# A change to a kernel

A Trainium2 kernel in raw Bass. Each change is traced through the code before it is run; then its result is given, and at the end why.

## The inputs

The reference program's inputs, by name, type and shape:

~~~text
r_bottom_output: float32 [512, 128]
ids: int32 [512, 26]
tbl_0: float32 [1250, 128]
tbl_1: float32 [1250, 128]
tbl_2: float32 [1250, 128]
tbl_3: float32 [1250, 128]
tbl_4: float32 [1000, 128]
tbl_5: float32 [1250, 128]
tbl_6: float32 [1000, 128]
tbl_7: float32 [125000, 128]
tbl_8: float32 [1000, 128]
tbl_9: float32 [1250, 128]
tbl_10: float32 [1250, 128]
tbl_11: float32 [1000, 128]
tbl_12: float32 [12500, 128]
tbl_13: float32 [12500, 128]
tbl_14: float32 [1000, 128]
tbl_15: float32 [1000, 128]
tbl_16: float32 [1000, 128]
tbl_17: float32 [1000, 128]
tbl_18: float32 [1000, 128]
tbl_19: float32 [1000, 128]
tbl_20: float32 [1250, 128]
tbl_21: float32 [12500, 128]
tbl_22: float32 [1250, 128]
tbl_23: float32 [1000, 128]
tbl_24: float32 [1000, 128]
tbl_25: float32 [1000, 128]
W_top1: float32 [479, 512]
b_top1: float32 [512]
W_top2: float32 [512, 256]
b_top2: float32 [256]
W_top3: float32 [256, 1]
~~~

## The kernel

This version passes the check below.

~~~python
from contextlib import ExitStack
import concourse.bass as bass
from concourse import mybir
P = 128
B = 512
D = 128
FIELDS = 26
FEATS = FIELDS + 1
TILES = B // P
QUAD = 32
QUADS = P // QUAD
ONEHOT = [4, 6, 8, 11, 14, 15, 16, 17, 18, 19, 23]
GATHERED = [f for f in range(FIELDS) if f not in ONEHOT]
NH = len(ONEHOT)
NG = len(GATHERED)
LOOKED = 1 + NH
FEATURE_OF_SLOT = [0] + [1 + f for f in ONEHOT + GATHERED]
ROWS = 1000
OH_P = 125
OH_J = ROWS // OH_P
WHOLE = OH_P // 16 * 16
HALF = OH_J * D // 2
DELTAS = FEATS // 2
PAIRS = FEATS * DELTAS
ZCH = 3
PAIR_CHUNKS = [[0], [1, 2]]
ZI = FEATS // ZCH
ZK = ZI * DELTAS
H1 = 512
H2 = 256
N1 = H1 // P
GROUP_SIZES = [4, 4, 4, 3]
GROUPS = [list(range(sum(GROUP_SIZES[:g]), sum(GROUP_SIZES[:g + 1]))) for g in range(len(GROUP_SIZES))]
HALVES = 2
PER_BANK = QUAD // HALVES
PIECES = 4
PER_PIECE = QUAD // PIECES
WEIGHT_LOADS = 6
N2 = H2 // P
RAW_BUFS = 3
SPLIT_BUFS = 3
EMB_BUFS = 3
WARM_UP = 10
SPREAD_BANKS = 4
ALU = mybir.AluOpType
ACT = mybir.ActivationFunctionType
F32 = mybir.dt.float32
F16 = mybir.dt.float16
F32R = mybir.dt.float32r
I32 = mybir.dt.int32
U32 = mybir.dt.uint32
def work_order():
    steps = [("warm", 0)] + [("bcast", n) for n in range(SPREAD_BANKS)] + \
        [("ids", 0), ("onehot", 0), ("prepare", 0), ("ids", 1), ("prepare", 1), ("ids", 2), ("ids", 3)]
    spread = {0: [4, 5], 1: [6, 7], 2: [8, 9], 3: [10]}
    between = {0: [("bottom", 0), ("bottom_out", 0)], 1: [("turn", 0, 0)], 3: [("turn", 0, 1)], 5: [("turn", 0, 2)],
               6: [("turn", 0, 3)], 8: [("turn", 1, 0)], 9: [("turn", 1, 1)], 10: [("turn", 1, 2)]}
    for n in range(NH):
        steps.append(("product", n))
        steps += [("bcast", later) for later in spread.get(n, [])]
        if n + 1 < NH:
            steps.append(("onehot", n + 1))
        if n + 2 < NH:
            steps.append(("prepare", n + 2))
        steps.append(("product_out", n))
        steps += [("ids", later) for later in spread.get(n, [])]
        steps += between.get(n, [])
    return steps + [
        ("base", 0, 0), ("gram", 0, 0), ("turn", 1, 3), ("gram", 0, 1), ("base", 0, 1), ("gram", 0, 2), ("turn", 2, 0),
        ("gram", 0, 3), ("relayout", 0), ("pack", 0),
        ("turn", 2, 1), ("gram", 1, 0), ("pairs", 0, 0), ("gram", 1, 1), ("pairs", 0, 1), ("layer1", 0, 0),
        ("gram", 1, 2), ("layer1", 0, 1), ("gram", 1, 3), ("relayout", 1), ("pack", 1),
        ("layer2", 0), ("sum", 0), ("turn", 2, 2), ("base", 1, 0), ("base", 1, 1), ("turn", 2, 3),
        ("gram", 2, 0), ("pairs", 1, 0), ("dot", 0), ("pairs", 1, 1), ("gram", 2, 1), ("layer1", 1, 0),
        ("gram", 2, 2), ("layer1", 1, 1), ("gram", 2, 3), ("relayout", 2), ("pack", 2),
        ("layer2", 1), ("sum", 1), ("turn", 3, 0), ("turn", 3, 1), ("base", 2, 0), ("base", 2, 1),
        ("pairs", 2, 0), ("pairs", 2, 1), ("dot", 1), ("base", 3, 0), ("turn", 3, 2),
        ("layer1", 2, 0), ("layer1", 2, 1), ("base", 3, 1), ("turn", 3, 3),
        ("gram", 3, 0), ("gram", 3, 1), ("layer2", 2), ("sum", 2), ("gram", 3, 2), ("gram", 3, 3),
        ("relayout", 3), ("pack", 3), ("dot", 2), ("pairs", 3, 0), ("pairs", 3, 1),
        ("layer1", 3, 0), ("layer1", 3, 1), ("layer2", 3), ("sum", 3), ("dot", 3)]
def dlrm_tower(nc, x, out):
    with ExitStack() as ctx:
        def sb(name, shape, dt=F32):
            return ctx.enter_context(nc.sbuf_tensor(name, shape, dt))
        def sem(name):
            return ctx.enter_context(nc.semaphore(name))
        idx = sb("idx", [P, TILES, FIELDS], I32)
        ids_int = sb("ids_int", [NH, B], I32)
        ids_row = sb("ids_row", [NH, B], F16)
        pick = sb("pick", [NH, NH], F16)
        ids_rel = sb("ids_rel", [P, NH, B], F16)
        emb = sb("emb", [P, EMB_BUFS, NG, D])
        bottom = sb("bottom", [P, TILES, D])
        bottom_t = sb("bottom_t", [D, B])
        feat = sb("feat", [D, B, QUAD])
        table = sb("table", [P, RAW_BUFS, OH_J * D])
        table_hi = sb("table_hi", [P, SPLIT_BUFS, OH_J * D], F32R)
        table_lo = sb("table_lo", [P, SPLIT_BUFS, OH_J * D], F32R)
        onehot = sb("onehot", [P, OH_J, B], F32R)
        minus_row = sb("minus_row", [P, 1])
        row_copy = sb("row_copy", [P, 1])
        ident = sb("ident", [P, P])
        z = sb("z", [P, FEATS + DELTAS, QUAD])
        pairs = sb("pairs", [P, ZCH, ZI, DELTAS])
        z_t = sb("z_t", [P, ZCH * P])
        w1 = sb("w1", [P, ZCH + 1, H1])
        w2 = sb("w2", [P, N1, H2])
        w3 = sb("w3", [P, N2])
        b1 = sb("b1", [P, N1])
        b2 = sb("b2", [P, N2])
        h1 = sb("h1", [P, N1, P])
        h2 = sb("h2", [P, N2, P])
        y = sb("y", [1, B])
        turn = ctx.enter_context(nc.psum_tensor("turn", [P, 2, 512], F32))
        gps = ctx.enter_context(nc.psum_tensor("gps", [P, 2, 2, 512], F32))
        mps = ctx.enter_context(nc.psum_tensor("mps", [P, 2, 512], F32))
        idx_in = [sem(f"idx_in{i}") for i in range(2)]
        bottom_in = sem("bottom_in")
        ids_in = sem("ids_in")
        ids_row_ready = sem("ids_row_ready")
        pick_ready = sem("pick_ready")
        ids_spread = sem("ids_spread")
        table_in = [sem(f"table_in{i}") for i in range(RAW_BUFS)]
        w_in = sem("w_in")
        gathered = [[sem(f"gathered{t}_{g}") for g in range(len(GROUPS))] for t in range(TILES)]
        minus_row_ready = sem("minus_row_ready")
        ident_zero = sem("ident_zero")
        ident_ready = sem("ident_ready")
        pad_zero = sem("pad_zero")
        bottom_turned = sem("bottom_turned")
        ids_ready = sem("ids_ready")
        hi_first_half = sem("hi_first_half")
        hi_ready = sem("hi_ready")
        lo_first_half = sem("lo_first_half")
        lo_ready = sem("lo_ready")
        onehot_ready = sem("onehot_ready")
        onehot_used = sem("onehot_used")
        product_done = sem("product_done")
        product_out = sem("product_out")
        turned = sem("turned")
        turn_free = [sem(f"turn_free{i}") for i in range(2)]
        gram_done = sem("gram_done")
        z_ready = sem("z_ready")
        z_all_ready = sem("z_all_ready")
        pairs_act = sem("pairs_act")
        pairs_dve = sem("pairs_dve")
        z_turned = sem("z_turned")
        l1_done = sem("l1_done")
        h1_act = sem("h1_act")
        h1_dve = sem("h1_dve")
        l2_done = sem("l2_done")
        h2_act = sem("h2_act")
        h2_dve = sem("h2_dve")
        dot_done = sem("dot_done")
        out_done = sem("out_done")
        steps = work_order()
        turn_use = {step: u for u, step in enumerate(s for s in steps if s[0] in ("bottom", "turn", "pairs", "dot"))}
        turn_count = {step: n + 1 for n, step in enumerate(s for s in steps if s[0] == "turn")}
        def groups_until(t):
            return max(n for step, n in turn_count.items() if step[1] == t)
        def mlp_bank(t, bank):
            return gps[:, (t + 1) % 2, bank, :] if t == TILES - 1 else mps[:, bank, :]
        def turn_bank(step):
            return turn_use[step] % 2
        def spread_bank(n):
            return (mps[:, 0, :], mps[:, 1, :], gps[:, 0, 1, :], gps[:, 1, 1, :])[n % SPREAD_BANKS]
        def gram_rows(t, rows):
            return gps[:, t % 2, :, :].rearrange("p h (r g) -> p g h r", g=QUAD)[:, 0:rows]
        def zdiag(c):
            whole = z[:, :, :]
            return bass.AP(tensor=whole.tensor, offset=whole.offset + ZI * c * (QUAD + 1) + QUAD,
                           ap=[list(whole.ap[0]), [QUAD + 1, ZI], [QUAD, DELTAS]])
        block = ctx.enter_context(nc.Block())
        @block.sync
        def _(sp):
            def buffer_free(n):
                if n >= RAW_BUFS:
                    sp.wait_ge(lo_ready, n - RAW_BUFS + 1)
            sp.dma_start(idx[:, 0, :], x["ids"][0:P, :]).then_inc(idx_in[0], 16)
            for n in range(NH):
                buffer_free(n)
                src = x[f"tbl_{ONEHOT[n]}"].rearrange("(p j) d -> p (j d)", j=OH_J)
                sp.dma_start(table[0:WHOLE, n % RAW_BUFS, :], src[0:WHOLE]).then_inc(table_in[n % RAW_BUFS], 16)
                sp.dma_start(table[WHOLE:OH_P, n % RAW_BUFS, :], src[WHOLE:OH_P]
                             ).then_inc(table_in[n % RAW_BUFS], 16)
                if n == 1:
                    sp.dma_start(bottom[:, :, :], x["r_bottom_output"].rearrange("(t p) d -> p t d", p=P)
                                 ).then_inc(bottom_in, 16)
                    sp.dma_start(idx[:, 1:TILES, :], x["ids"][P:B, :].rearrange("(t p) f -> p t f", p=P)
                                 ).then_inc(idx_in[1], 16)
                if n == NH - 4:
                    sp.dma_start(w1[0:ZK, 0:ZCH, :], x["W1_pairs"].rearrange("(c k) n -> k c n", k=ZK)
                                 ).then_inc(w_in, 16)
                if n == NH - 3:
                    sp.dma_start(w1[:, ZCH, :], x["W1_bottom"]).then_inc(w_in, 16)
                    sp.dma_start(w2[:, :, :], x["W_top2"].rearrange("(c k) n -> k c n", k=P)).then_inc(w_in, 16)
            sp.dma_start(w3[:, :], x["W3_cols"]).then_inc(w_in, 16)
            sp.dma_start(b1[:, :], x["b1_cols"]).then_inc(w_in, 16)
            sp.dma_start(b2[:, :], x["b2_cols"]).then_inc(w_in, 16)
            for bank in range(2):
                sp.wait_ge(turn_free[bank], sum(u % 2 == bank for u in turn_use.values()))
            sp.dma_start(out.rearrange("b o -> o b"), y[:, :]).then_inc(out_done, 16)
            sp.wait_ge(out_done, 16)
        @block.gpsimd
        def _(pool):
            nc.gpsimd.iota(minus_row[:, :], [[1, 1]], base=0, channel_multiplier=-OH_J,
                           allow_small_or_imprecise_dtypes=True).then_inc(minus_row_ready, 1)
            nc.gpsimd.memset(ident[:, :], 0.0).then_inc(ident_zero, 1)
            pool.wait_ge(ident_zero, 1)
            nc.gpsimd.affine_select(out=ident[:, :], in_=ident[:, :], compare_op=ALU.not_equal, fill=1.0, base=0,
                                    pattern=[[-1, P]], channel_multiplier=1).then_inc(ident_ready, 1)
            for t in range(TILES):
                if t < 2:
                    pool.wait_ge(idx_in[t], 16)
                for g, members in enumerate(GROUPS):
                    if t >= EMB_BUFS:
                        pool.wait_ge(turned, turn_count[("turn", t - EMB_BUFS, g)])
                    for m in members:
                        f = GATHERED[m]
                        nc.gpsimd.indirect_dma_start(
                            emb[:, t % EMB_BUFS, m, :], None, x[f"tbl_{f}"],
                            bass.IndirectOffsetOnAxis(ap=idx[:, t, f:f + 1].bitcast(U32), axis=0),
                        ).then_inc(gathered[t][g], 16)
        @block.scalar
        def _(act):
            act.dma_start(ids_int[:, :], x["ids_by_slot"]).then_inc(ids_in, 16)
            act.wait_ge(minus_row_ready, 1)
            nc.scalar.activation(row_copy[:, :], minus_row[:, :], ACT.Identity)
            act.wait_ge(ident_ready, 1)
            nc.scalar.copy(pick[:, :], ident[0:NH, 0:NH]).then_inc(pick_ready, 1)
            for step in steps:
                kind, t = step[:2]
                if kind == "bottom_out":
                    act.wait_ge(bottom_turned, 1)
                    nc.scalar.copy(bottom_t[:, :].rearrange("d (t s r) -> d t s r", s=QUADS, r=QUAD),
                                   turn[:, 0, :].rearrange("d (t r s) -> d t s r", s=QUADS, r=QUAD))
                    nc.scalar.copy(feat[:, :, 0], turn[:, 0, :]).then_inc(turn_free[0], 1)
                elif kind == "ids":
                    act.wait_ge(ids_spread, t + 1)
                    nc.scalar.activation(ids_rel[:, t, :], spread_bank(t), ACT.Identity,
                                         bias=minus_row[:, 0:1]).then_inc(ids_ready, 1)
                elif kind == "prepare":
                    act.wait_ge(table_in[t % RAW_BUFS], 32 * (t // RAW_BUFS + 1))
                    if t >= SPLIT_BUFS:
                        act.wait_ge(product_done, t - SPLIT_BUFS + 1)
                    if t == 0:
                        nc.scalar.copy(table_hi[0:OH_P, 0, 0:HALF], table[0:OH_P, 0, 0:HALF]).then_inc(hi_first_half, 1)
                    part = slice(HALF if t == 0 else 0, OH_J * D)
                    nc.scalar.copy(table_hi[0:OH_P, t % SPLIT_BUFS, part], table[0:OH_P, t % RAW_BUFS, part]
                                   ).then_inc(hi_ready, 1)
                elif kind == "product_out":
                    act.wait_ge(product_done, t + 1)
                    nc.scalar.copy(feat[:, :, 1 + t], gps[:, t % 2, 0, :]).then_inc(product_out, 1)
                elif kind == "turn":
                    act.wait_ge(turned, turn_count[step])
                    members = GROUPS[step[2]]
                    m0 = LOOKED + members[0]
                    nc.scalar.copy(feat[:, t * P:(t + 1) * P, m0:m0 + len(members)],
                                   turn[:, turn_bank(step), 0:len(members) * P].rearrange("d (m b) -> d b m", b=P)
                                   ).then_inc(turn_free[turn_bank(step)], 1)
                elif kind == "pack":
                    if t >= 1:
                        act.wait_ge(z_turned, 2 * t)
                    act.wait_ge(z_ready, t + 1)
                    nc.scalar.copy(pairs[:, 0, :, :], zdiag(0)).then_inc(pairs_act, 1)
                    act.wait_ge(z_all_ready, t + 1)
                    nc.scalar.copy(pairs[:, 1, :, :], zdiag(1)).then_inc(pairs_act, 1)
                elif kind == "layer1" and step[2] == 0:
                    act.wait_ge(w_in, 16 * WEIGHT_LOADS)
                    act.wait_ge(l1_done, 2 * t + 1)
                    for m in (0, 1):
                        last = nc.scalar.activation(h1[:, m, :], mlp_bank(t, 1)[:, m * P:(m + 1) * P], ACT.Relu,
                                                    bias=b1[:, m:m + 1])
                    last.then_inc(h1_act, 1)
                elif kind == "sum":
                    act.wait_ge(l2_done, 2 * t + 1)
                    nc.scalar.activation(h2[:, 0, :], mlp_bank(t, 1)[:, 2 * P:3 * P], ACT.Relu, bias=b2[:, 0:1]
                                         ).then_inc(h2_act, 1)
                elif kind == "dot":
                    act.wait_ge(dot_done, t + 1)
                    nc.scalar.copy(y[:, t * P:(t + 1) * P].rearrange("o (r s) -> o s r", s=QUADS),
                                   turn[0:1, turn_bank(step), 0:P].rearrange("o (s r) -> o s r", s=QUADS)
                                   ).then_inc(turn_free[turn_bank(step)], 1)
        @block.vector
        def _(dve):
            nc.vector.memset(feat[:, :, FEATS:QUAD], 0.0).then_inc(pad_zero, 1)
            dve.wait_ge(ids_in, 16)
            nc.vector.tensor_copy(ids_row[:, :], ids_int[:, :]).then_inc(ids_row_ready, 1)
            for step in steps:
                kind, t = step[:2]
                if kind == "prepare":
                    dve.wait_ge(hi_ready, t + 1)
                    if t == 0:
                        dve.wait_ge(hi_first_half, 1)
                        nc.vector.tensor_tensor(table_lo[0:OH_P, 0, 0:HALF], table[0:OH_P, 0, 0:HALF],
                                                table_hi[0:OH_P, 0, 0:HALF].bitcast(F32), ALU.subtract
                                                ).then_inc(lo_first_half, 1)
                    part = slice(HALF if t == 0 else 0, OH_J * D)
                    nc.vector.tensor_tensor(table_lo[0:OH_P, t % SPLIT_BUFS, part], table[0:OH_P, t % RAW_BUFS, part],
                                            table_hi[0:OH_P, t % SPLIT_BUFS, part].bitcast(F32), ALU.subtract
                                            ).then_inc(lo_ready, 1)
                elif kind == "onehot":
                    dve.wait_ge(ids_ready, t + 1)
                    for j in range(OH_J):
                        if t >= 1 and j < OH_J - 1:
                            dve.wait_ge(onehot_used, (t - 1) * (OH_J - 1) + j + 1)
                        elif t >= 1:
                            dve.wait_ge(product_done, t)
                        nc.vector.tensor_scalar(onehot[0:OH_P, j, :], ids_rel[0:OH_P, t, :], float(j), None,
                                                ALU.is_equal).then_inc(onehot_ready, 1)
                elif kind == "relayout":
                    dve.wait_ge(gram_done, t + 1)
                    if t >= 1:
                        dve.wait_ge(pairs_act, 2 * t)
                        dve.wait_ge(pairs_dve, t)
                    nc.vector.transpose(z[:, 0:FEATS, :].rearrange("p g (h r) -> p g h r", h=HALVES),
                                        gram_rows(t, FEATS)).then_inc(z_ready, 1)
                    nc.vector.transpose(z[:, FEATS:FEATS + DELTAS, :].rearrange("p g (h r) -> p g h r", h=HALVES),
                                        gram_rows(t, DELTAS)).then_inc(z_all_ready, 1)
                elif kind == "pack":
                    dve.wait_ge(z_all_ready, t + 1)
                    if t >= 1:
                        dve.wait_ge(z_turned, 2 * t)
                    nc.vector.tensor_copy(pairs[:, 2, :, :], zdiag(2)).then_inc(pairs_dve, 1)
                elif kind == "pairs":
                    if t >= 1:
                        dve.wait_ge(l1_done, 2 * t)
                    dve.wait_ge(z_turned, 2 * t + step[2] + 1)
                    chunks = PAIR_CHUNKS[step[2]]
                    nc.vector.tensor_copy(z_t[0:ZK, chunks[0] * P:(chunks[-1] + 1) * P],
                                          turn[0:ZK, turn_bank(step), 0:len(chunks) * P]
                                          ).then_inc(turn_free[turn_bank(step)], 1)
                elif kind == "layer1" and step[2] == 1:
                    dve.wait_ge(w_in, 16 * WEIGHT_LOADS)
                    dve.wait_ge(l1_done, 2 * t + 2)
                    for m in (2, 3):
                        nc.vector.tensor_scalar(h1[:, m, :], mlp_bank(t, 0)[:, (m - 2) * P:(m - 1) * P],
                                                b1[:, m:m + 1], 0.0, ALU.add, ALU.max).then_inc(h1_dve, 1)
                elif kind == "sum":
                    dve.wait_ge(l2_done, 2 * t + 2)
                    nc.vector.tensor_scalar(h2[:, 1, :], mlp_bank(t, 0)[:, 2 * P:3 * P], b2[:, 1:2], 0.0,
                                            ALU.add, ALU.max).then_inc(h2_dve, 1)
        @block.tensor
        def _(pe):
            def turn_bank_free(step):
                u = turn_use[step]
                if u >= 2:
                    pe.wait_ge(turn_free[u % 2], u // 2)
                return u % 2
            def turn_result_read(step):
                pe.wait_ge(turn_free[turn_use[step] % 2], turn_use[step] // 2 + 1)
            for step in steps:
                kind, t = step[:2]
                if kind == "warm":
                    pe.wait_ge(ident_ready, 1)
                    for _ in range(WARM_UP):
                        nc.tensor.transpose(turn[:, 1, 0:P], ident[:, :], ident[:, :])
                elif kind == "bcast":
                    if t == 0:
                        pe.wait_ge(pick_ready, 1)
                        pe.wait_ge(ids_row_ready, 1)
                    if t >= SPREAD_BANKS:
                        pe.wait_ge(ids_ready, t - SPREAD_BANKS + 1)
                    nc.tensor.matmul(spread_bank(t), pick[:, t:t + 1].to_broadcast([NH, P]), ids_row[:, :],
                                     start=True, stop=True).then_inc(ids_spread, 1)
                elif kind == "bottom":
                    pe.wait_ge(bottom_in, 16)
                    for tile in range(TILES):
                        last = nc.tensor.transpose(turn[:, 0, tile * P:(tile + 1) * P], bottom[:, tile, :],
                                                   ident[:, :])
                    last.then_inc(bottom_turned, 1)
                elif kind == "product":
                    if t >= 2:
                        pe.wait_ge(product_out, t - 1)
                    if t == 0:
                        pe.wait_ge(hi_first_half, 1)
                    else:
                        pe.wait_ge(hi_ready, t + 1)
                    passes = [(j, part) for part in (0, 1) for j in range(OH_J)] if t == 0 else \
                        [(j, part) for j in range(OH_J) for part in (0, 1)]
                    for i, (j, part) in enumerate(passes):
                        if t == 0 and (j, part) == (OH_J // 2, 0):
                            pe.wait_ge(hi_ready, 1)
                        if t == 0 and (j, part) == (0, 1):
                            pe.wait_ge(lo_first_half, 1)
                        if (j, part) == ((OH_J // 2, 1) if t == 0 else (0, 1)):
                            pe.wait_ge(lo_ready, t + 1)
                        if part == 0:
                            pe.wait_ge(onehot_ready, t * OH_J + j + 1)
                        mm = nc.tensor.matmul(gps[:, t % 2, 0, :],
                                              (table_hi, table_lo)[part][0:OH_P, t % SPLIT_BUFS, j * D:(j + 1) * D],
                                              onehot[0:OH_P, j, :], start=(i == 0), stop=(i == 2 * OH_J - 1))
                        if part == 1:
                            mm.then_inc(onehot_used if j < OH_J - 1 else product_done, 1)
                elif kind == "turn":
                    g = step[2]
                    bank = turn_bank_free(step)
                    pe.wait_ge(gathered[t][g], 16 * len(GROUPS[g]))
                    for i, m in enumerate(GROUPS[g]):
                        last = nc.tensor.transpose(turn[:, bank, i * P:(i + 1) * P], emb[:, t % EMB_BUFS, m, :],
                                                   ident[:, :])
                    last.then_inc(turned, 1)
                elif kind == "gram":
                    piece = step[2]
                    c, first = divmod(piece * PER_PIECE, PER_BANK)
                    if piece == 0:
                        for step_before in list(turn_count)[groups_until(t) - 2:groups_until(t)]:
                            turn_result_read(step_before)
                    if t == 0 and piece == 0:
                        pe.wait_ge(pad_zero, 1)
                        pe.wait_ge(product_out, NH)
                    if piece == 0 and t >= 2:
                        pe.wait_ge(z_all_ready, t - 1)
                    for i in range(first, first + PER_PIECE):
                        for s in range(QUADS):
                            b = t * P + (c * PER_BANK + i) * QUADS + s
                            last = nc.tensor.matmul(gps[QUAD * s:QUAD * (s + 1), t % 2, c, i * QUAD:(i + 1) * QUAD],
                                                    feat[:, b, :], feat[:, b, :], start=True, stop=True)
                    if piece == PIECES - 1:
                        last.then_inc(gram_done, 1)
                elif kind == "base":
                    half = step[2]
                    if t == 0:
                        pe.wait_ge(w_in, 16 * WEIGHT_LOADS)
                    elif t == TILES - 1:
                        pe.wait_ge(z_all_ready, t)
                    elif half == 0:
                        pe.wait_ge(h2_act, t)
                    else:
                        pe.wait_ge(h2_dve, t)
                    for m in (2 * half, 2 * half + 1):
                        nc.tensor.matmul(mlp_bank(t, 1 - half)[:, m % 2 * P:(m % 2 + 1) * P],
                                         w1[:, ZCH, m * P:(m + 1) * P], bottom_t[:, t * P:(t + 1) * P],
                                         start=(m == 2 * half), stop=False,
                                         skip_group_check=True)
                elif kind == "pairs":
                    bank = turn_bank_free(step)
                    pe.wait_ge(pairs_act, 2 * t + step[2] + 1)
                    if step[2] == 1:
                        pe.wait_ge(pairs_dve, t + 1)
                    for i, c in enumerate(PAIR_CHUNKS[step[2]]):
                        last = nc.tensor.transpose(turn[0:ZK, bank, i * P:(i + 1) * P],
                                                   pairs[:, c, :, :].rearrange("p i d -> p (i d)"), ident[:, :])
                    last.then_inc(z_turned, 1)
                elif kind == "layer1":
                    turn_result_read(("pairs", t, 0))
                    for part in range(len(PAIR_CHUNKS)):
                        if part == 1:
                            turn_result_read(("pairs", t, 1))
                        for m in (2 * step[2], 2 * step[2] + 1):
                            for c in PAIR_CHUNKS[part]:
                                last = nc.tensor.matmul(mlp_bank(t, 1 - m // 2)[:, m % 2 * P:(m % 2 + 1) * P],
                                                        w1[0:ZK, c, m * P:(m + 1) * P], z_t[0:ZK, c * P:(c + 1) * P],
                                                        start=False, stop=(c == ZCH - 1), skip_group_check=True)
                    last.then_inc(l1_done, 1)
                elif kind == "layer2":
                    pe.wait_ge(h1_act, t + 1)
                    for m in range(N2):
                        for c in range(N1):
                            if m == 0 and c >= 2:
                                pe.wait_ge(h1_dve, 2 * t + c - 1)
                            last = nc.tensor.matmul(mlp_bank(t, 1 - m)[:, 2 * P:3 * P], w2[:, c, m * P:(m + 1) * P],
                                                    h1[:, c, :], start=(c == 0), stop=(c == N1 - 1),
                                                    skip_group_check=True)
                        last.then_inc(l2_done, 1)
                elif kind == "dot":
                    bank = turn_bank_free(step)
                    pe.wait_ge(h2_act, t + 1)
                    pe.wait_ge(h2_dve, t + 1)
                    for m in range(N2):
                        last = nc.tensor.matmul(turn[0:1, bank, 0:P], w3[:, m:m + 1], h2[:, m, :], start=(m == 0),
                                                stop=(m == N2 - 1))
                    last.then_inc(dot_done, 1)
def pair_rows():
    rows = []
    for i in range(FEATS):
        for delta in range(1, DELTAS + 1):
            a, b = sorted((FEATURE_OF_SLOT[i], FEATURE_OF_SLOT[(i + delta) % FEATS]))
            rows.append(a * FEATS - a * (a + 1) // 2 + b - a - 1)
    return rows
def kernel(**inputs):
    import numpy as np
    import concourse.bacc as bacc
    from concourse.bass_utils import run_bass_kernel_spmd
    given = {name: np.asarray(a) for name, a in inputs.items()}
    w1 = given["W_top1"]
    sent = {name: given[name] for name in ["r_bottom_output", "ids", "W_top2"] + [f"tbl_{f}" for f in range(FIELDS)]}
    sent["ids_by_slot"] = given["ids"].T[ONEHOT]
    sent["W1_pairs"] = w1[pair_rows()]
    sent["W1_bottom"] = w1[PAIRS:]
    sent["b1_cols"] = given["b_top1"].reshape(N1, P).T
    sent["b2_cols"] = given["b_top2"].reshape(N2, P).T
    sent["W3_cols"] = given["W_top3"].reshape(N2, P).T
    nc = bacc.Bacc("TRN2", target_bir_lowering=False, num_devices=1)
    arrays, args = {}, {}
    for name, a in sent.items():
        a = np.ascontiguousarray(a)
        arrays[f"in_{name}_dram"] = a
        args[name] = nc.dram_tensor(f"in_{name}_dram", a.shape, mybir.dt.from_np(a.dtype), kind="ExternalInput").ap()
    out = nc.dram_tensor("out_0_dram", (B, 1), F32, kind="ExternalOutput").ap()
    dlrm_tower(nc, args, out)
    r = run_bass_kernel_spmd(nc, [arrays], core_ids=[0])
    return r.results[0]["out_0_dram"]
~~~

## The check

Each version is built for the chip and then run in the instruction-level simulator with its race detector on. The run must end, and the outputs must be finite and agree with the reference within bounds. A version can fail by a data race, a semaphore race, a deadlock, NaN or inf, wrong values, a read of memory that it has not written, or a refusal by the build. The simulator fills memory that was never written with NaN and refuses most reads of bytes that still belong to an earlier tile.

## Change 1, to the kernel above

~~~diff
--- before.py
+++ after.py
@@ -41,7 +41,8 @@
 SPLIT_BUFS = 3
 EMB_BUFS = 3
 WARM_UP = 10
-SPREAD_BANKS = 4
+SPREAD_FIRST = 7
+SPREAD_AGAIN = [0, 1, 3, 4]
 ALU = mybir.AluOpType
 ACT = mybir.ActivationFunctionType
 F32 = mybir.dt.float32
@@ -50,20 +51,21 @@
 I32 = mybir.dt.int32
 U32 = mybir.dt.uint32
 def work_order():
-    steps = [("warm", 0)] + [("bcast", n) for n in range(SPREAD_BANKS)] + \
-        [("ids", 0), ("onehot", 0), ("prepare", 0), ("ids", 1), ("prepare", 1), ("ids", 2), ("ids", 3)]
-    spread = {0: [4, 5], 1: [6, 7], 2: [8, 9], 3: [10]}
-    between = {0: [("bottom", 0), ("bottom_out", 0)], 1: [("turn", 0, 0)], 3: [("turn", 0, 1)], 5: [("turn", 0, 2)],
-               6: [("turn", 0, 3)], 8: [("turn", 1, 0)], 9: [("turn", 1, 1)], 10: [("turn", 1, 2)]}
+    steps = [("warm", 0)] + [("bcast", n) for n in range(SPREAD_FIRST)] + \
+        [("ids", 0), ("onehot", 0, 0), ("prepare", 0, 0), ("onehot", 0, 1), ("prepare", 0, 1)] + \
+        [("ids", n) for n in range(1, 5)] + [("prepare", 1)] + [("ids", n) for n in range(5, SPREAD_FIRST)] + \
+        [("product", 0, 0), ("bcast", 7), ("bcast", 8), ("product", 0, 1), ("bcast", 9), ("bcast", 10)]
+    between = {0: [("ids", 7), ("ids", 8)], 1: [("ids", 9), ("ids", 10), ("bottom", 0), ("bottom_out", 0)],
+               2: [("turn", 0, 0)], 3: [("turn", 0, 1)], 5: [("turn", 0, 2)], 6: [("turn", 0, 3)],
+               8: [("turn", 1, 0)], 9: [("turn", 1, 1)], 10: [("turn", 1, 2)]}
     for n in range(NH):
-        steps.append(("product", n))
-        steps += [("bcast", later) for later in spread.get(n, [])]
+        if n >= 1:
+            steps.append(("product", n))
         if n + 1 < NH:
             steps.append(("onehot", n + 1))
         if n + 2 < NH:
             steps.append(("prepare", n + 2))
         steps.append(("product_out", n))
-        steps += [("ids", later) for later in spread.get(n, [])]
         steps += between.get(n, [])
     return steps + [
         ("base", 0, 0), ("gram", 0, 0), ("turn", 1, 3), ("gram", 0, 1), ("base", 0, 1), ("gram", 0, 2), ("turn", 2, 0),
@@ -74,10 +76,9 @@
         ("gram", 2, 0), ("pairs", 1, 0), ("dot", 0), ("pairs", 1, 1), ("gram", 2, 1), ("layer1", 1, 0),
         ("gram", 2, 2), ("layer1", 1, 1), ("gram", 2, 3), ("relayout", 2), ("pack", 2),
         ("layer2", 1), ("sum", 1), ("turn", 3, 0), ("turn", 3, 1), ("base", 2, 0), ("base", 2, 1),
-        ("pairs", 2, 0), ("pairs", 2, 1), ("dot", 1), ("base", 3, 0), ("turn", 3, 2),
-        ("layer1", 2, 0), ("layer1", 2, 1), ("base", 3, 1), ("turn", 3, 3),
-        ("gram", 3, 0), ("gram", 3, 1), ("layer2", 2), ("sum", 2), ("gram", 3, 2), ("gram", 3, 3),
-        ("relayout", 3), ("pack", 3), ("dot", 2), ("pairs", 3, 0), ("pairs", 3, 1),
+        ("pairs", 2, 0), ("pairs", 2, 1), ("dot", 1), ("base", 3, 0), ("turn", 3, 2), ("base", 3, 1), ("turn", 3, 3),
+        ("gram", 3, 0), ("layer1", 2, 0), ("gram", 3, 1), ("gram", 3, 2), ("layer1", 2, 1), ("gram", 3, 3),
+        ("relayout", 3), ("pack", 3), ("layer2", 2), ("sum", 2), ("pairs", 3, 0), ("pairs", 3, 1), ("dot", 2),
         ("layer1", 3, 0), ("layer1", 3, 1), ("layer2", 3), ("sum", 3), ("dot", 3)]
 def dlrm_tower(nc, x, out):
     with ExitStack() as ctx:
@@ -164,7 +165,11 @@
         def turn_bank(step):
             return turn_use[step] % 2
         def spread_bank(n):
-            return (mps[:, 0, :], mps[:, 1, :], gps[:, 0, 1, :], gps[:, 1, 1, :])[n % SPREAD_BANKS]
+            first = [mps[:, 0, :], mps[:, 1, :], gps[:, 1, 0, :], gps[:, 0, 1, :], gps[:, 1, 1, :],
+                     turn[:, 0, :], turn[:, 1, :]]
+            return (first + [first[used] for used in SPREAD_AGAIN])[n]
+        def chunks_of(step):
+            return range(OH_J // 2 * step[2], OH_J // 2 * (step[2] + 1)) if len(step) == 3 else range(OH_J)
         def gram_rows(t, rows):
             return gps[:, t % 2, :, :].rearrange("p h (r g) -> p g h r", g=QUAD)[:, 0:rows]
         def zdiag(c):
@@ -184,17 +189,14 @@
                 sp.dma_start(table[0:WHOLE, n % RAW_BUFS, :], src[0:WHOLE]).then_inc(table_in[n % RAW_BUFS], 16)
                 sp.dma_start(table[WHOLE:OH_P, n % RAW_BUFS, :], src[WHOLE:OH_P]
                              ).then_inc(table_in[n % RAW_BUFS], 16)
-                if n == 1:
+                if n == 2:
                     sp.dma_start(bottom[:, :, :], x["r_bottom_output"].rearrange("(t p) d -> p t d", p=P)
                                  ).then_inc(bottom_in, 16)
                     sp.dma_start(idx[:, 1:TILES, :], x["ids"][P:B, :].rearrange("(t p) f -> p t f", p=P)
                                  ).then_inc(idx_in[1], 16)
-                if n == NH - 4:
-                    sp.dma_start(w1[0:ZK, 0:ZCH, :], x["W1_pairs"].rearrange("(c k) n -> k c n", k=ZK)
-                                 ).then_inc(w_in, 16)
-                if n == NH - 3:
-                    sp.dma_start(w1[:, ZCH, :], x["W1_bottom"]).then_inc(w_in, 16)
-                    sp.dma_start(w2[:, :, :], x["W_top2"].rearrange("(c k) n -> k c n", k=P)).then_inc(w_in, 16)
+            sp.dma_start(w1[:, ZCH, :], x["W1_bottom"]).then_inc(w_in, 16)
+            sp.dma_start(w1[0:ZK, 0:ZCH, :], x["W1_pairs"].rearrange("(c k) n -> k c n", k=ZK)).then_inc(w_in, 16)
+            sp.dma_start(w2[:, :, :], x["W_top2"].rearrange("(c k) n -> k c n", k=P)).then_inc(w_in, 16)
             sp.dma_start(w3[:, :], x["W3_cols"]).then_inc(w_in, 16)
             sp.dma_start(b1[:, :], x["b1_cols"]).then_inc(w_in, 16)
             sp.dma_start(b2[:, :], x["b2_cols"]).then_inc(w_in, 16)
@@ -240,7 +242,7 @@
                     act.wait_ge(ids_spread, t + 1)
                     nc.scalar.activation(ids_rel[:, t, :], spread_bank(t), ACT.Identity,
                                          bias=minus_row[:, 0:1]).then_inc(ids_ready, 1)
-                elif kind == "prepare":
+                elif kind == "prepare" and step[2:] != (1,):
                     act.wait_ge(table_in[t % RAW_BUFS], 32 * (t // RAW_BUFS + 1))
                     if t >= SPLIT_BUFS:
                         act.wait_ge(product_done, t - SPLIT_BUFS + 1)
@@ -273,6 +275,10 @@
                         last = nc.scalar.activation(h1[:, m, :], mlp_bank(t, 1)[:, m * P:(m + 1) * P], ACT.Relu,
                                                     bias=b1[:, m:m + 1])
                     last.then_inc(h1_act, 1)
+                elif kind == "layer1" and t == TILES - 1:
+                    act.wait_ge(l1_done, 2 * t + 3)
+                    nc.scalar.activation(h1[:, 3, :], mlp_bank(t, 0)[:, P:2 * P], ACT.Relu, bias=b1[:, 3:4]
+                                         ).then_inc(h1_act, 1)
                 elif kind == "sum":
                     act.wait_ge(l2_done, 2 * t + 1)
                     nc.scalar.activation(h2[:, 0, :], mlp_bank(t, 1)[:, 2 * P:3 * P], ACT.Relu, bias=b2[:, 0:1]
@@ -289,20 +295,20 @@
             nc.vector.tensor_copy(ids_row[:, :], ids_int[:, :]).then_inc(ids_row_ready, 1)
             for step in steps:
                 kind, t = step[:2]
-                if kind == "prepare":
+                if kind == "prepare" and step[2:] == (0,):
+                    dve.wait_ge(hi_first_half, 1)
+                    nc.vector.tensor_tensor(table_lo[0:OH_P, 0, 0:HALF], table[0:OH_P, 0, 0:HALF],
+                                            table_hi[0:OH_P, 0, 0:HALF].bitcast(F32), ALU.subtract
+                                            ).then_inc(lo_first_half, 1)
+                elif kind == "prepare":
                     dve.wait_ge(hi_ready, t + 1)
-                    if t == 0:
-                        dve.wait_ge(hi_first_half, 1)
-                        nc.vector.tensor_tensor(table_lo[0:OH_P, 0, 0:HALF], table[0:OH_P, 0, 0:HALF],
-                                                table_hi[0:OH_P, 0, 0:HALF].bitcast(F32), ALU.subtract
-                                                ).then_inc(lo_first_half, 1)
                     part = slice(HALF if t == 0 else 0, OH_J * D)
                     nc.vector.tensor_tensor(table_lo[0:OH_P, t % SPLIT_BUFS, part], table[0:OH_P, t % RAW_BUFS, part],
                                             table_hi[0:OH_P, t % SPLIT_BUFS, part].bitcast(F32), ALU.subtract
                                             ).then_inc(lo_ready, 1)
                 elif kind == "onehot":
                     dve.wait_ge(ids_ready, t + 1)
-                    for j in range(OH_J):
+                    for j in chunks_of(step):
                         if t >= 1 and j < OH_J - 1:
                             dve.wait_ge(onehot_used, (t - 1) * (OH_J - 1) + j + 1)
                         elif t >= 1:
@@ -334,7 +340,7 @@
                 elif kind == "layer1" and step[2] == 1:
                     dve.wait_ge(w_in, 16 * WEIGHT_LOADS)
                     dve.wait_ge(l1_done, 2 * t + 2)
-                    for m in (2, 3):
+                    for m in (2, 3) if t < TILES - 1 else (2,):
                         nc.vector.tensor_scalar(h1[:, m, :], mlp_bank(t, 0)[:, (m - 2) * P:(m - 1) * P],
                                                 b1[:, m:m + 1], 0.0, ALU.add, ALU.max).then_inc(h1_dve, 1)
                 elif kind == "sum":
@@ -360,12 +366,13 @@
                     if t == 0:
                         pe.wait_ge(pick_ready, 1)
                         pe.wait_ge(ids_row_ready, 1)
-                    if t >= SPREAD_BANKS:
-                        pe.wait_ge(ids_ready, t - SPREAD_BANKS + 1)
+                    if t >= SPREAD_FIRST:
+                        pe.wait_ge(ids_ready, SPREAD_AGAIN[t - SPREAD_FIRST] + 1)
                     nc.tensor.matmul(spread_bank(t), pick[:, t:t + 1].to_broadcast([NH, P]), ids_row[:, :],
                                      start=True, stop=True).then_inc(ids_spread, 1)
                 elif kind == "bottom":
                     pe.wait_ge(bottom_in, 16)
+                    pe.wait_ge(ids_ready, SPREAD_FIRST)
                     for tile in range(TILES):
                         last = nc.tensor.transpose(turn[:, 0, tile * P:(tile + 1) * P], bottom[:, tile, :],
                                                    ident[:, :])
@@ -373,24 +380,28 @@
                 elif kind == "product":
                     if t >= 2:
                         pe.wait_ge(product_out, t - 1)
+                    elif t == 1:
+                        pe.wait_ge(ids_ready, 3)
+                    chunks = chunks_of(step)
                     if t == 0:
+                        passes = [(j, part) for part in (0, 1) for j in chunks]
+                    else:
+                        passes = [(j, part) for j in chunks for part in (0, 1)]
+                    if step == ("product", 0, 0):
                         pe.wait_ge(hi_first_half, 1)
                     else:
                         pe.wait_ge(hi_ready, t + 1)
-                    passes = [(j, part) for part in (0, 1) for j in range(OH_J)] if t == 0 else \
-                        [(j, part) for j in range(OH_J) for part in (0, 1)]
-                    for i, (j, part) in enumerate(passes):
-                        if t == 0 and (j, part) == (OH_J // 2, 0):
-                            pe.wait_ge(hi_ready, 1)
-                        if t == 0 and (j, part) == (0, 1):
+                    for j, part in passes:
+                        if part == 1 and step == ("product", 0, 0) and j == chunks[0]:
                             pe.wait_ge(lo_first_half, 1)
-                        if (j, part) == ((OH_J // 2, 1) if t == 0 else (0, 1)):
+                        elif part == 1 and j == chunks[0]:
                             pe.wait_ge(lo_ready, t + 1)
                         if part == 0:
                             pe.wait_ge(onehot_ready, t * OH_J + j + 1)
                         mm = nc.tensor.matmul(gps[:, t % 2, 0, :],
                                               (table_hi, table_lo)[part][0:OH_P, t % SPLIT_BUFS, j * D:(j + 1) * D],
-                                              onehot[0:OH_P, j, :], start=(i == 0), stop=(i == 2 * OH_J - 1))
+                                              onehot[0:OH_P, j, :], start=(j == 0 and part == 0),
+                                              stop=(j == OH_J - 1 and part == 1))
                         if part == 1:
                             mm.then_inc(onehot_used if j < OH_J - 1 else product_done, 1)
                 elif kind == "turn":
@@ -445,20 +456,28 @@
                     last.then_inc(z_turned, 1)
                 elif kind == "layer1":
                     turn_result_read(("pairs", t, 0))
-                    for part in range(len(PAIR_CHUNKS)):
-                        if part == 1:
+                    ms = (2 * step[2], 2 * step[2] + 1)
+                    if t == TILES - 1:
+                        turn_result_read(("pairs", t, 1))
+                        order = [(m, c) for m in ms for c in range(ZCH)]
+                    else:
+                        order = [(m, c) for chunks in PAIR_CHUNKS for m in ms for c in chunks]
+                    for i, (m, c) in enumerate(order):
+                        if t < TILES - 1 and c == PAIR_CHUNKS[1][0] and m == ms[0]:
                             turn_result_read(("pairs", t, 1))
-                        for m in (2 * step[2], 2 * step[2] + 1):
-                            for c in PAIR_CHUNKS[part]:
-                                last = nc.tensor.matmul(mlp_bank(t, 1 - m // 2)[:, m % 2 * P:(m % 2 + 1) * P],
-                                                        w1[0:ZK, c, m * P:(m + 1) * P], z_t[0:ZK, c * P:(c + 1) * P],
-                                                        start=False, stop=(c == ZCH - 1), skip_group_check=True)
+                        last = nc.tensor.matmul(mlp_bank(t, 1 - m // 2)[:, m % 2 * P:(m % 2 + 1) * P],
+                                                w1[0:ZK, c, m * P:(m + 1) * P], z_t[0:ZK, c * P:(c + 1) * P],
+                                                start=False, stop=(c == ZCH - 1), skip_group_check=True)
+                        if t == TILES - 1 and (m, c) == (2, ZCH - 1):
+                            last.then_inc(l1_done, 1)
                     last.then_inc(l1_done, 1)
                 elif kind == "layer2":
                     pe.wait_ge(h1_act, t + 1)
                     for m in range(N2):
                         for c in range(N1):
-                            if m == 0 and c >= 2:
+                            if m == 0 and c == 3 and t == TILES - 1:
+                                pe.wait_ge(h1_act, t + 2)
+                            elif m == 0 and c >= 2:
                                 pe.wait_ge(h1_dve, 2 * t + c - 1)
                             last = nc.tensor.matmul(mlp_bank(t, 1 - m)[:, 2 * P:3 * P], w2[:, c, m * P:(m + 1) * P],
                                                     h1[:, c, :], start=(c == 0), stop=(c == N1 - 1),
~~~

### Trace

1. The hunks, in order.
- Constants: `SPREAD_FIRST = 7`, `SPREAD_AGAIN = [0, 1, 3, 4]`.
- `work_order` head: seven early `bcast`; `onehot`, `prepare` and `product` of slot 0 split in halves; `bottom` and `("turn", 0, 0)` move one slot later.
- `work_order` tail: `layer1` 2, `layer2` 2, `sum` 2 and `dot` 2 move later; `turn_use` of both `pairs` 3 steps and of `dot` 2 changes.
- `spread_bank`: adds `gps[:, 1, 0]`, `turn[:, 0]`, `turn[:, 1]`; new `chunks_of`.
- SP: `bottom` and `idx` loads move to n == 2; weight loads move after the loop, still six.
- ACT: skips `("prepare", 0, 1)`; new activation writes `h1[:, 3]` from `mlp_bank(3, 0)[:, P:2 * P]`, waits `l1_done`, increments `h1_act`.
- DVE: `prepare` 0 split; `onehot` by chunks; `layer1` of tile 3 does m = 2 only.
- PE: new waits on `ids_ready`; product passes, `start`/`stop`; `layer1` order for tile 3 with an extra `l1_done`; `layer2` waits `h1_act`.

2. Spread banks. Slots 0 to 6 go to mps0, mps1, gps[1,0], gps[0,1], gps[1,1], turn0, turn1. Slots 7 to 10 reuse first[0], [1], [3], [4] and wait `ids_ready` 1, 2, 4, 5. ACT does `ids` in order 0 to 10, so count k+1 means slot k was read. Each wait names the earlier reader of that bank. The four reuses are ordered.

3. Other users of those banks. `bcast` 6 writes turn1 after the `warm` transposes on PE; the Trainium skill, "PSUM — Partial Sum Buffer", states that matmuls start and complete in program order. `product` 1 writes gps[1,0] behind `pe.wait_ge(ids_ready, 3)`, which covers `ids` 2. `bottom` writes turn0 behind `ids_ready >= 7`, covering `ids` 5 and 6; `("turn", 0, 0)` has u = 1, writes turn1 and follows that wait on PE. `base` 0 and `gram` 0 write mps and gps after `product` 10, which waits `onehot_ready` of slot 10, which waits `ids_ready >= 11`. All are covered.

4. Can the head stall? ACT runs `ids` 0, `prepare` (0,0), `ids` 1 to 4, `prepare` 1, `ids` 5, 6, `prepare` 2, `product_out` 0, `ids` 7, 8. PE runs `bcast` 0 to 6, `product` (0,0), `bcast` 7, 8 (needs `ids_ready` 2), `product` (0,1), `bcast` 9, 10 (needs 5). DVE runs `onehot` (0,0), low first half, `onehot` (0,1), low second half, `prepare` 1, `onehot` 1. `product` (0,0) needs `hi_first_half`, `onehot_ready` 1 to 4 and `lo_first_half`, all early. `product` (0,1) needs `hi_ready` 1, `onehot_ready` 5 to 8, `lo_ready` 1. `product_out` 0 needs only `product_done` 1. Every wait has a producer that does not depend on it.

5. Split product. Chunks 0 to 3 read table columns 0 to 511, the first `HALF` = 512; chunks 4 to 7 read the second. `start` is set only at (0, 0), `stop` at (7, 1). Between the halves `bcast` 7 and 8 use `start=True` on mps0 and mps1, not on gps[0,0], so the group's bits survive. `onehot_used` rises at part 1 for j = 0 to 6, seven times in order, and `product_done` at j = 7. The DVE wait `(t - 1) * 7 + j + 1` still matches.

6. SP and Pool. At n == 2 `buffer_free` has not waited yet. `idx_in[1]` is awaited by Pool before tile 1. The weights follow the load of table 10, which waits `lo_ready >= 8`; `w_in` reaches 96 = 16 × 6 before `base` (0,0) passes. Nothing that feeds `lo_ready` waits on `w_in`.

7. Tail order, tile 2. `base` 3 writes `mlp_bank(3, ·)` = gps[:, 0, ·] behind `z_all_ready >= 3`, relayout of tile 2. `gram` 3 writes gps[:, 1] behind `z_all_ready >= 2`. `layer1` 2 accumulates in mps, which `gram` 3 does not touch. DVE order is `pairs` (2,·), `layer1` (2,1), `relayout` 3, `pack` 3, `sum` 2, `pairs` (3,·). `pairs` (3,0) waits `l1_done >= 6`, reached after `layer1` (2,1), so `z_t` is free. `dot` 2 waits `h2_act` and `h2_dve >= 3` from `sum` 2. `sum` 3 overwrites `h2` after `l2_done >= 7`, whose matmul follows `dot` 2 on PE. The number of turn-bank steps is unchanged and each is read in order on alternating banks. No cycle and no unordered pair appears here.

8. `l1_done` for tile 3. It stands at 6 after tile 2. `layer1` (3,0) has ms = (0, 1); `(m, c) == (2, ZCH - 1)` never holds, so the final increment gives 7, and ACT's wait `2 * t + 1` = 7 matches. `layer1` (3,1) has order (2,0), (2,1), (2,2), (3,0), (3,1), (3,2). The increment at (2,2) gives 8, the last gives 9. DVE waits `2 * t + 2` = 8, ACT waits `2 * t + 3` = 9. The counts are reachable, and `h1_act` reaches 5 = t + 2 for `layer2`.

9. Which bank do m = 2 and m = 3 use? Both write `mlp_bank(t, 1 - m // 2)` = `mlp_bank(3, 0)` = gps[:, 0, 0, :]: m = 2 columns 0 to 127, m = 3 columns 128 to 255, all 128 partitions, one 2 KiB bank.

10. Is DVE's read ordered against the m = 3 matmuls? DVE passes `dve.wait_ge(l1_done, 2 * t + 2)` at 8 and reads `mlp_bank(t, 0)[:, 0:P]`. At that moment PE still has (3,0), (3,1), (3,2) to write into columns 128 to 255 of the same bank. No PE wait stands between (2,2) and (3,0): the `turn_result_read` inside the loop is under `t < TILES - 1`. Before the change DVE's wait at 8 came after all six matmuls. The Trainium skill, "PSUM — Partial Sum Buffer", states that two engines on one bank and quadrant collide even at disjoint columns, and that guards go by bank, not by address. The DVE read and the three PE writes are unordered on every schedule: a PSUM bank conflict.

11. The new ACT read. It waits `l1_done >= 9`, so it follows PE's writes. It reads columns 128 to 255 of gps[:, 0, 0] while DVE may still read columns 0 to 127; no semaphore links the two, and the same page counts read against read. This is a second conflict on that bank. The operands themselves are legal: PSUM input, SBUF output, `b1[:, 3:4]` loaded behind the `w_in` wait ACT passed earlier.

12. `layer2` 3. m = 0 waits `h1_act` 4, `h1_dve >= 2 * 3 + 2 - 1` = 7 (six from tiles 0 to 2, one from m = 2), then `h1_act` 5. m = 1 writes `mlp_bank(3, 0)[:, 2 * P:3 * P]` after both readers are done. This part is ordered.

13. Forecast. The head reordering, the bank reuse and the tail order close on quoted waits, with no deadlock or count mismatch. The first fault is step 10, structural and independent of timing: DVE reads gps[:, 0, 0] while PE writes the same bank. Step 11 follows it. The columns are disjoint, so the values would be right if only bytes were compared. The version is expected to fail by a data race, a PSUM bank conflict.

Verdict before the run: it fails with a data race (chance of passing: 12 in 100).

### Result

The version failed with a data race.

~~~text
PsumBankConflict: PSUM bank conflict (core 0): DVE READ(gps) and the earlier PE WRITE(gps) both use PSUM bank 2, partitions 0-31, and nothing orders them: the earlier instruction is PE instruction #879 and engine DVE is only synchronized with PE instructions through #876.
Prior Instruction I-1858 :  PE Matmult out=[dt.float32@gps_set+128:[[2048, 128], [1, 128]]] in=[dt.float32@z_t_set+256:[[384, 117], [1, 128]], dt.float32@w1_set+1408:[[2048, 117], [1, 128]]] start_tensor_calc=False stop_tensor_calc=True tile_size=(128, 128) tile_position=(0, 0)  update:S[l1_done]++1
Current Instruction I-739 : DVE TensorScalarPtr wait:S[l1_done]>=8 out=[dt.float32@h1_set+256:[[512, 128], [1, 128]]] in=[dt.float32@gps_set:[[2048, 128], [1, 128]], dt.float32@b1_set+2:[[4, 128], [1, 1]], 0] op0=AluOpType.add reverse0=False op1=AluOpType.max reverse1=False apply_transpose=False is_tensor_scalar_addr=False is_scalar_tensor_tensor=False is_tensor_tensor_scan=False negate_second_output=False  update:S[h1_dve]++1
  Fil
~~~

## Trying a fix

Step 10: DVE I-739, past l1_done>=8 (PE #876), reads gps bank 2; PE #879, I-1858, writes its gps+128. The message is cut at "Fil". DVE must wait for 9; step 11's ACT read must wait for h1_dve 7. Guards suffice without moving m = 3 to another bank.

~~~diff
--- before.py
+++ after.py
@@ -278,4 +278,5 @@
                 elif kind == "layer1" and t == TILES - 1:
                     act.wait_ge(l1_done, 2 * t + 3)
+                    act.wait_ge(h1_dve, 2 * t + 1)
                     nc.scalar.activation(h1[:, 3, :], mlp_bank(t, 0)[:, P:2 * P], ACT.Relu, bias=b1[:, 3:4]
                                          ).then_inc(h1_act, 1)
@@ -340,5 +341,5 @@
                 elif kind == "layer1" and step[2] == 1:
                     dve.wait_ge(w_in, 16 * WEIGHT_LOADS)
-                    dve.wait_ge(l1_done, 2 * t + 2)
+                    dve.wait_ge(l1_done, 2 * t + (2 if t < TILES - 1 else 3))
                     for m in (2, 3) if t < TILES - 1 else (2,):
                         nc.vector.tensor_scalar(h1[:, m, :], mlp_bank(t, 0)[:, (m - 2) * P:(m - 1) * P],
~~~

At 9 all six matmuls of layer1 (3,1) are complete, so DVE reads the bank alone. h1_dve reaches 7 through six earlier increments and the one for m = 2, so ACT reads after DVE. DVE waits only for PE there, and PE reaches 9 before layer2, so no cycle forms. The layer2 waits still cover both readers. The remaining risk is a fault in the reordered tail that the first message hid. Chance of passing: 90 in 100.

The patched version passed the check.

The pass confirms that the DVE and PE conflict is gone. The patched version was not run on a chip, and no run tested the new ACT wait alone. The patch cures the fault but gives up the overlap: DVE starts after all six matmuls, ACT after DVE, and no wait uses count 8 alone. "DVE waits only for PE there" is false: `dve.wait_ge(w_in, 16 * WEIGHT_LOADS)` precedes it, already met. Giving m = 3 a bank of its own that is free at that point would be another mend; it was not run.

## Why change 1 failed

The Trainium skill, "PSUM — Partial Sum Buffer", gives the rule: two engines on one bank and quadrant need an order, even at disjoint columns. Before the change, the same DVE wait was met only by the last matmul of the step, and DVE alone read that bank for m = 2 and m = 3. On a chip an overlap raises `PSUM_COLLISION` and can return wrong data, by that page; not run.

The trace in hindsight. Step 10 decided it, on the counts of step 8 and the shared bank of step 9. The second conflict, ACT against DVE in step 11, was never reported by a run: the first message stops at the PE and DVE pair, and the patch ordered both pairs at once. It rests on the skill page and on the absence of a wait between the two readers. The patched version keeps the head reordering, the bank reuse, the moved loads and the tail order, so its pass supports steps 2 to 7 in the simulator only. It also keeps the ACT activation for m = 3 and both `h1_act` waits of `layer2`, in line with step 12.

To carry over. When a change adds an earlier increment inside a run of matmuls so that a reader can start sooner, recount which matmul now meets each existing wait and check whether later matmuls still write the same PSUM bank and quadrant. Disjoint columns of one bank do not separate two engines.
